# Moving one tile's QKV projection, squares and rotation per group into the feed-forward phase, between the up and down projections

A Trainium2 kernel in raw Bass, reviewed for correctness before it was run.

## The reference

~~~python
import numpy as np
import jax
import jax.numpy as jnp
def _softmax(x, axis=-1):
    return jax.nn.softmax(x, axis=axis)
def _gelu(x):
    return jax.nn.gelu(x, approximate=True)
def _silu(x):
    return jax.nn.silu(x)
def _sigmoid(x):
    return jax.nn.sigmoid(x)
def _layernorm(x, axis=-1, eps=1e-05):
    m = jnp.mean(x, axis=axis, keepdims=True)
    v = jnp.var(x, axis=axis, keepdims=True)
    return (x - m) / jnp.sqrt(v + eps)
def _scatter_add(tgt, idx, src, axis=0):
    return tgt.at[idx].add(src)
def _segment_sum(src, seg, n):
    return jax.ops.segment_sum(src, seg, n)
kernel_name = 'mk_sandwich_d1_jaxref_r8_98fb61'
def setup_inputs(seed: int=0):
    np.random.seed(seed)
    _w = jnp.asarray
    def _L0_attn_setup():
        import jax, jax.numpy as jnp
        import numpy as np
        def log_g(x):
            return jnp.where(x >= 0.0, jnp.log(jax.nn.relu(x) + 0.5), -jax.nn.softplus(-x))
        def _reference_tuple_inner(x, W_hg, W_out):
            H = W_hg.shape[0] // 2
            hg = jnp.einsum('btd,hd->bth', x, W_hg)
            hidden, gate = (hg[..., :H], hg[..., H:])
            log_coeffs = -jax.nn.softplus(gate)
            log_values = -jax.nn.softplus(-gate) + log_g(hidden)
            def combine(p1, p2):
                logA1, logB1 = p1
                logA2, logB2 = p2
                return (logA2 + logA1, jnp.logaddexp(logA2 + logB1, logB2))
            logA, logB = jax.lax.associative_scan(combine, (log_coeffs, log_values), axis=1)
            h = jnp.exp(logB)
            h_n = h[:, -1:]
            out = jnp.einsum('bth,oh->bto', h, W_out)
            return (out, h_n)
        key = jax.random.key(seed)
        k_x, k_w1, k_w2 = jax.random.split(key, 3)
        B, T, D_in, H, D_out = (4, 512, 128, 128, 128)
        x = jax.random.normal(k_x, (B, T, D_in), dtype=jnp.float32)
        W_hg = jax.random.normal(k_w1, (2 * H, D_in), dtype=jnp.float32) / np.sqrt(D_in)
        W_out = jax.random.normal(k_w2, (D_out, H), dtype=jnp.float32) / np.sqrt(H)
        return {'x': x, 'W_hg': W_hg, 'W_out': W_out}
    _L0_attn_in = _L0_attn_setup()
    def _L0_ffn_setup():
        import jax, jax.numpy as jnp
        import numpy as np
        DIM = 128
        DEPTH = 2
        HEADS = 8
        DIM_HEAD = 64
        WINDOW = 64
        INNER = HEADS * DIM_HEAD
        HID = int(DIM * 4 * 2 / 3)
        B, N = (2, 1024)
        QK_SCALE = 8.0
        def shift_token(t):
            t1, t2 = jnp.split(t, 2, axis=-1)
            t2 = jnp.pad(t2, ((0, 0), (1, 0), (0, 0)))[:, :-1]
            return jnp.concatenate([t1, t2], axis=-1)
        def l2norm(t):
            return t / jnp.clip(jnp.linalg.norm(t, axis=-1, keepdims=True), 1e-12)
        def rotate_half(x):
            x1, x2 = jnp.split(x, 2, axis=-1)
            return jnp.concatenate([-x2, x1], axis=-1)
        def rotary_xpos(q, k):
            n = q.shape[-2]
            half_idx = jnp.arange(0, DIM_HEAD, 2, dtype=jnp.float32)
            inv_freq = 1.0 / 10000.0 ** (half_idx / DIM_HEAD)
            t = jnp.arange(n, dtype=jnp.float32)
            freqs = t[:, None] * inv_freq[None, :]
            freqs = jnp.concatenate([freqs, freqs], axis=-1)
            base = (half_idx + 0.4 * DIM_HEAD) / (1.4 * DIM_HEAD)
            power = (t - n // 2) / float(WINDOW // 2)
            scale = base[None, :] ** power[:, None]
            scale = jnp.concatenate([scale, scale], axis=-1)
            cos, sin = (jnp.cos(freqs), jnp.sin(freqs))
            q = q * cos * scale + rotate_half(q) * sin * scale
            k = k * cos / scale + rotate_half(k) * sin / scale
            return (q, k)
        def local_attention(q, k, v):
            b, h, n, d = q.shape
            w = n // WINDOW
            bq = q.reshape(b, h, w, WINDOW, d) * QK_SCALE
            bk = k.reshape(b, h, w, WINDOW, d)
            bv = v.reshape(b, h, w, WINDOW, d)
            def look_around(t):
                p = jnp.pad(t, ((0, 0), (0, 0), (1, 0), (0, 0), (0, 0)))
                return jnp.concatenate([p[:, :, :w], p[:, :, 1:]], axis=3)
            bk, bv = (look_around(bk), look_around(bv))
            bt = jnp.arange(n).reshape(w, WINDOW)
            btp = jnp.pad(bt, ((1, 0), (0, 0)), constant_values=-1)
            btk = jnp.concatenate([btp[:w], btp[1:]], axis=1)
            sim = jnp.einsum('bhwid,bhwjd->bhwij', bq, bk)
            i = bt[:, :, None]
            j = btk[:, None, :]
            mask = (i < j) | (i > j + WINDOW) | (j == -1)
            sim = jnp.where(mask, -jnp.finfo(sim.dtype).max, sim)
            attn = jax.nn.softmax(sim, axis=-1)
            out = jnp.einsum('bhwij,bhwjd->bhwid', attn, bv)
            return out.reshape(b, h, n, d)
        def _layer(x, wqkv, qs, ksc, wo, lg, lb, w1, b1, w2, b2):
            b, n, _ = x.shape
            h = shift_token(x)
            qkv = h @ wqkv
            q, k, v = jnp.split(qkv, 3, axis=-1)
            to_heads = lambda t: t.reshape(b, n, HEADS, DIM_HEAD).transpose(0, 2, 1, 3)
            q, k, v = (to_heads(q), to_heads(k), to_heads(v))
            q = l2norm(q) * qs
            k = l2norm(k) * ksc
            q, k = rotary_xpos(q, k)
            o = local_attention(q, k, v)
            o = o.transpose(0, 2, 1, 3).reshape(b, n, INNER)
            x = x + o @ wo
            h = shift_token(x)
            mu = h.mean(-1, keepdims=True)
            var = h.var(-1, keepdims=True)
            h = (h - mu) / jnp.sqrt(var + 1e-05) * lg + lb
            h = h @ w1 + b1
            a, g = jnp.split(h, 2, axis=-1)
            h = a * jax.nn.gelu(g, approximate=False)
            x = x + h @ w2 + b2
            return x
        key = jax.random.key(seed)
        ks = jax.random.split(key, 6)
        return {'x': jax.random.normal(ks[0], (B, N, DIM), jnp.float32), 'wqkv': jax.random.normal(ks[1], (DEPTH, DIM, 3 * INNER), jnp.float32) * 0.02, 'q_scale': jnp.ones((DEPTH, DIM_HEAD), jnp.float32), 'k_scale': jnp.ones((DEPTH, DIM_HEAD), jnp.float32), 'wo': jax.random.normal(ks[2], (DEPTH, INNER, DIM), jnp.float32) * 0.02, 'ln_g': jnp.ones((DEPTH, DIM), jnp.float32), 'ln_b': jnp.zeros((DEPTH, DIM), jnp.float32), 'w1': jax.random.normal(ks[3], (DEPTH, DIM, 2 * HID), jnp.float32) * 0.02, 'b1': jnp.zeros((DEPTH, 2 * HID), jnp.float32), 'w2': jax.random.normal(ks[4], (DEPTH, HID, DIM), jnp.float32) * 0.02, 'b2': jnp.zeros((DEPTH, DIM), jnp.float32)}
    _L0_ffn_in = _L0_ffn_setup()
    _d = {'L0_attn_x': _L0_attn_in['x'], 'L0_attn_W_hg': _L0_attn_in['W_hg'], 'L0_attn_W_out': _L0_attn_in['W_out'], 'L0_ffn_wqkv': _L0_ffn_in['wqkv'], 'L0_ffn_q_scale': _L0_ffn_in['q_scale'], 'L0_ffn_k_scale': _L0_ffn_in['k_scale'], 'L0_ffn_wo': _L0_ffn_in['wo'], 'L0_ffn_ln_g': _L0_ffn_in['ln_g'], 'L0_ffn_ln_b': _L0_ffn_in['ln_b'], 'L0_ffn_w1': _L0_ffn_in['w1'], 'L0_ffn_b1': _L0_ffn_in['b1'], 'L0_ffn_w2': _L0_ffn_in['w2'], 'L0_ffn_b2': _L0_ffn_in['b2']}
    _x0 = _d['L0_attn_x']
    _d['L0_attn_x'] = jax.random.normal(jax.random.fold_in(jax.random.key(seed), 1), (1, 2048, 128), dtype=_x0.dtype)
    del _x0
    return _d
def reference(L0_attn_x, L0_attn_W_hg, L0_attn_W_out, L0_ffn_wqkv, L0_ffn_q_scale, L0_ffn_k_scale, L0_ffn_wo, L0_ffn_ln_g, L0_ffn_ln_b, L0_ffn_w1, L0_ffn_b1, L0_ffn_w2, L0_ffn_b2):
    def _L0_attn_ref(x, W_hg, W_out):
        import jax, jax.numpy as jnp
        import numpy as np
        def log_g(x):
            return jnp.where(x >= 0.0, jnp.log(jax.nn.relu(x) + 0.5), -jax.nn.softplus(-x))
        def _reference_tuple_inner(x, W_hg, W_out):
            H = W_hg.shape[0] // 2
            hg = jnp.einsum('btd,hd->bth', x, W_hg)
            hidden, gate = (hg[..., :H], hg[..., H:])
            log_coeffs = -jax.nn.softplus(gate)
            log_values = -jax.nn.softplus(-gate) + log_g(hidden)
            def combine(p1, p2):
                logA1, logB1 = p1
                logA2, logB2 = p2
                return (logA2 + logA1, jnp.logaddexp(logA2 + logB1, logB2))
            logA, logB = jax.lax.associative_scan(combine, (log_coeffs, log_values), axis=1)
            h = jnp.exp(logB)
            h_n = h[:, -1:]
            out = jnp.einsum('bth,oh->bto', h, W_out)
            return (out, h_n)
        return _reference_tuple_inner(x, W_hg, W_out)[0]
    def _L0_ffn_ref(x, wqkv, q_scale, k_scale, wo, ln_g, ln_b, w1, b1, w2, b2):
        import jax, jax.numpy as jnp
        import numpy as np
        DIM = 128
        DEPTH = 2
        HEADS = 8
        DIM_HEAD = 64
        WINDOW = 64
        INNER = HEADS * DIM_HEAD
        HID = int(DIM * 4 * 2 / 3)
        B, N = (2, 1024)
        QK_SCALE = 8.0
        def shift_token(t):
            t1, t2 = jnp.split(t, 2, axis=-1)
            t2 = jnp.pad(t2, ((0, 0), (1, 0), (0, 0)))[:, :-1]
            return jnp.concatenate([t1, t2], axis=-1)
        def l2norm(t):
            return t / jnp.clip(jnp.linalg.norm(t, axis=-1, keepdims=True), 1e-12)
        def rotate_half(x):
            x1, x2 = jnp.split(x, 2, axis=-1)
            return jnp.concatenate([-x2, x1], axis=-1)
        def rotary_xpos(q, k):
            n = q.shape[-2]
            half_idx = jnp.arange(0, DIM_HEAD, 2, dtype=jnp.float32)
            inv_freq = 1.0 / 10000.0 ** (half_idx / DIM_HEAD)
            t = jnp.arange(n, dtype=jnp.float32)
            freqs = t[:, None] * inv_freq[None, :]
            freqs = jnp.concatenate([freqs, freqs], axis=-1)
            base = (half_idx + 0.4 * DIM_HEAD) / (1.4 * DIM_HEAD)
            power = (t - n // 2) / float(WINDOW // 2)
            scale = base[None, :] ** power[:, None]
            scale = jnp.concatenate([scale, scale], axis=-1)
            cos, sin = (jnp.cos(freqs), jnp.sin(freqs))
            q = q * cos * scale + rotate_half(q) * sin * scale
            k = k * cos / scale + rotate_half(k) * sin / scale
            return (q, k)
        def local_attention(q, k, v):
            b, h, n, d = q.shape
            w = n // WINDOW
            bq = q.reshape(b, h, w, WINDOW, d) * QK_SCALE
            bk = k.reshape(b, h, w, WINDOW, d)
            bv = v.reshape(b, h, w, WINDOW, d)
            def look_around(t):
                p = jnp.pad(t, ((0, 0), (0, 0), (1, 0), (0, 0), (0, 0)))
                return jnp.concatenate([p[:, :, :w], p[:, :, 1:]], axis=3)
            bk, bv = (look_around(bk), look_around(bv))
            bt = jnp.arange(n).reshape(w, WINDOW)
            btp = jnp.pad(bt, ((1, 0), (0, 0)), constant_values=-1)
            btk = jnp.concatenate([btp[:w], btp[1:]], axis=1)
            sim = jnp.einsum('bhwid,bhwjd->bhwij', bq, bk)
            i = bt[:, :, None]
            j = btk[:, None, :]
            mask = (i < j) | (i > j + WINDOW) | (j == -1)
            sim = jnp.where(mask, -jnp.finfo(sim.dtype).max, sim)
            attn = jax.nn.softmax(sim, axis=-1)
            out = jnp.einsum('bhwij,bhwjd->bhwid', attn, bv)
            return out.reshape(b, h, n, d)
        def _layer(x, wqkv, qs, ksc, wo, lg, lb, w1, b1, w2, b2):
            b, n, _ = x.shape
            h = shift_token(x)
            qkv = h @ wqkv
            q, k, v = jnp.split(qkv, 3, axis=-1)
            to_heads = lambda t: t.reshape(b, n, HEADS, DIM_HEAD).transpose(0, 2, 1, 3)
            q, k, v = (to_heads(q), to_heads(k), to_heads(v))
            q = l2norm(q) * qs
            k = l2norm(k) * ksc
            q, k = rotary_xpos(q, k)
            o = local_attention(q, k, v)
            o = o.transpose(0, 2, 1, 3).reshape(b, n, INNER)
            x = x + o @ wo
            h = shift_token(x)
            mu = h.mean(-1, keepdims=True)
            var = h.var(-1, keepdims=True)
            h = (h - mu) / jnp.sqrt(var + 1e-05) * lg + lb
            h = h @ w1 + b1
            a, g = jnp.split(h, 2, axis=-1)
            h = a * jax.nn.gelu(g, approximate=False)
            x = x + h @ w2 + b2
            return x
        for l in range(DEPTH):
            x = _layer(x, wqkv[l], q_scale[l], k_scale[l], wo[l], ln_g[l], ln_b[l], w1[l], b1[l], w2[l], b2[l])
        return x
    x = L0_attn_x
    x = x + _layernorm(_L0_attn_ref(_layernorm(x, axis=-1), L0_attn_W_hg, L0_attn_W_out), axis=-1)
    x = x + _layernorm(_L0_ffn_ref(_layernorm(x, axis=-1), L0_ffn_wqkv, L0_ffn_q_scale, L0_ffn_k_scale, L0_ffn_wo, L0_ffn_ln_g, L0_ffn_ln_b, L0_ffn_w1, L0_ffn_b1, L0_ffn_w2, L0_ffn_b2), axis=-1)
    return x
_drawn_inputs = setup_inputs
def setup_inputs(seed=0):
    import zlib
    import numpy as np
    out = dict(_drawn_inputs(seed))
    spreads = {'L0_ffn_q_scale': (1.0, 0.6),
     'L0_ffn_k_scale': (1.0, 0.6),
     'L0_ffn_ln_g': (1.0, 0.6),
     'L0_ffn_ln_b': (0.0, 0.8),
     'L0_ffn_b1': (0.0, 0.8),
     'L0_ffn_b2': (0.0, 0.8)}
    factors = {'L0_ffn_w1': 7.473, 'L0_ffn_w2': 7.205}
    for name, (base, spread) in spreads.items():
        noise = np.random.default_rng([zlib.crc32(name.encode()), seed]).standard_normal(out[name].shape)
        drawn = base * np.exp(spread * noise) if base else spread * noise
        out[name] = jnp.asarray(drawn.astype(out[name].dtype))
    for name, factor in factors.items():
        out[name] = (out[name] * factor).astype(out[name].dtype)
    return out
~~~

## The kernel before

This version passed the check below.

Parts that the change does not touch are left out, as marked.

~~~python
from contextlib import ExitStack
import numpy as np
import concourse.bass as bass
from concourse import mybir
F32 = mybir.dt.float32
F32R = mybir.dt.float32r
BF16 = mybir.dt.bfloat16
I32 = mybir.dt.int32
ALU = mybir.AluOpType
ACT = mybir.ActivationFunctionType
AX = mybir.AxisListType
P = 128
DIM = 128
N = 2048
HEADS, DH, WINDOW = 8, 64, 64
INNER = HEADS * DH
PAIRS = HEADS // 2
HID = int(DIM * 4 * 2 / 3)
DEPTH = 2
TILES = N // P
GT = 4
GROUPS = TILES // GT
GTOK = GT * P
LAST = DEPTH * GROUPS
CHUNKS = [(0, 128), (128, 128), (256, HID - 256)]
TAIL = HID - 256
TABW = 4 * DH
MASKED = -1.0e30
LN_EPS = 1e-5
NORM_FLOOR = 1e-24
RSQRT_SEED = 0x5F3759DF
CHAIN = {0: 5, 1: 6}
# ... lines 33 to 52 left out
def sandwich_kernel(nc, x, w_hg_t, w_out_t, wqkv, wo, ln_g, ln_b, w1, b1, w2, b2,
                    tables, head_scales, consts, out):
    ctx = ExitStack()
    with ctx:
        def sb(name, shape, dt=F32):
            return ctx.enter_context(nc.sbuf_tensor(name, shape, dt))
        def sem(name):
            return ctx.enter_context(nc.semaphore(name))
        group_in = nc.dram_tensor("group_in", (LAST, 1 + GTOK, DIM), F32, kind="Internal").ap()
# ... lines 62 to 133 left out
        bank = [ctx.enter_context(nc.psum_tensor(f"bank{i}", [P, 512], F32)) for i in range(4)]
        upper = ctx.enter_context(nc.psum_tensor("upper", [P, 4, 512], F32))
# ... lines 136 to 179 left out
        h2t_done, h2t_saved, h2_split = sem("h2t_done"), sem("h2t_saved"), sem("h2_split")
        up_done, gelu_done, gated_done = sem("up_done"), sem("gelu_done"), sem("gated_done")
        down_done, y_read, y_ready = sem("down_done"), sem("y_read"), sem("y_ready")
        out_ready, stored = sem("out_ready"), sem("stored")
        FIRST_LAYER = 32 * GROUPS
# ... lines 185 to 188 left out
        def need(eng, s, value):
            if isinstance(value, int) and value <= 0:
                return
            eng.wait_ge(s, value)
            if eng.engine == mybir.EngineType.SP and not isinstance(value, int):
                settle(eng)
        def settle(eng):
            eng.sem_inc(settled[eng.engine.name], 1)
        class At:
            def __init__(self, G, j, back, layer):
                n = j + 3 - back
                self.t = GT * G + n
                self.slot, self.par, self.group = n % GT, n % 2, G + n // GT
                if isinstance(self.t, int):
                    self.valid = 0 <= self.t < DEPTH * TILES
                    self.layer = self.t // TILES
                    self.first = self.t % TILES == 0
                else:
                    self.valid, self.layer, self.first = True, layer, False
        def passes(eng, body, steps=None):
            body(-1, 0)
            body(0, 0)
            for layer in range(DEPTH):
                G0, G1 = GROUPS * layer + 1, GROUPS * (layer + 1) - 1
                if steps:
# ... lines 214 to 240 left out
        def low_pieces(l):
            big = [(wqkv_lo[l], wqkv_raw[l], wqkv_hi[l], slice(n * INNER, (n + 1) * INNER)) for n in range(3)]
            return big + [(w1_lo[l], w1_raw[l], w1_hi[l], slice(n * HID, (n + 1) * HID)) for n in range(2)]
        PIECES = 5
        @block.sync
        def _(sp):
# ... lines 247 to 250 left out
            sp.dma_start(w_out_sb[:, :], w_out_t).then_inc(w_mix_in, 16)
            for l in range(DEPTH):
                sp.dma_start(wqkv_raw[l][:, :], wqkv[l]).then_inc(w_big_in[l], 16)
                sp.dma_start(w1_raw[l][:, :], w1[l]).then_inc(w_big_in[l], 16)
            sp.dma_start(tab_raw[:, :, :], tables[0]).then_inc(tab_in, 16)
            sp.dma_start(head_scale[:, :], head_scales[0:1].broadcast_to([P, TABW])).then_inc(tab_in, 16)
            for l in range(DEPTH):
                sp.dma_start(wo_sb[l][:, :, :], wo[l].rearrange("(c p) d -> p c d", p=P)).then_inc(w_ffn_in, 16)
                sp.dma_start(w2_sb[l][:, 0:2, :], w2[l][0:256].rearrange("(c p) d -> p c d", p=P)).then_inc(w_ffn_in, 16)
# ... lines 260 to 263 left out
                for part in range(2):
                    for c, (c0, cn) in enumerate(CHUNKS):
                        src = b1[l][part * HID + c0:part * HID + c0 + cn].rearrange("(p a) -> p a", a=1)
                        sp.dma_start(b1_sb[l][0:cn, 3 * part + c:3 * part + c + 1], src).then_inc(w_ffn_in, 16)
# ... lines 268 to 297 left out
            def store(F, layer):
                if layer == 0:
                    need(sp, y_ready, F + 1)
                    sp.dma_start(tiles_of(group_in[F + GROUPS, 1:1 + GTOK, :]), y[:, :, :]).then_inc(stored, 16)
                    if not (isinstance(F, int) and F == GROUPS - 1):
                        sp.dma_start(group_in[F + GROUPS + 1, 0:1, :], y[P - 1:P, GT - 1, :]).then_inc(stored, 16)
                else:
# ... lines 305 to 307 left out
            def store_mixed(g):
                sp.dma_start(tiles_of(group_in[g, 1:1 + GTOK, :]), group_tiles(normed, g)).then_inc(xf_stored, 16)
                if not (isinstance(g, int) and g == GROUPS - 1):
                    src = normed[P - 1:P, GT * g + GT - 1, :]
                    sp.dma_start(group_in[g + 1, 0:1, :], src).then_inc(xf_stored, 16)
# ... lines 313 to 325 left out
            def body(G, layer):
                number = isinstance(G, int)
                for j in range(GT):
                    cur = At(G, j, 0, layer)
                    if j == 0 and not (number and not 0 <= G < LAST - 1):
                        load_tables(G + 1)
                        if layer == 0 or (number and G <= GROUPS):
# ... lines 333 to 335 left out
                        load_group(G + 1)
                    ffn = j == 0 and not (number and G < 1)
                    if ffn:
                        load_h2(G - 1)
                    if cur.valid and not (number and cur.t < GT):
                        load_residual(cur.group, cur.slot)
                    if cur.valid:
# ... lines 343 to 346 left out
                    if ffn:
                        load_carry(G - 1)
                        if number and G == LAST:
                            store(LAST - 2, DEPTH - 1)
                if not (number and (G < 1 or G == LAST - 1)):
                    store(G - 1, (G - 1) // GROUPS if number else layer)
            passes(sp, body)
            sp.wait_ge(stored, FIRST_LAYER + 16 * GROUPS)
        @block.gpsimd
        def _(pool):
# ... lines 357 to 382 left out
            def norm_roots(t):
                pool.wait_ge(ss_ready, t + 1)
                settle(pool)
                pool.tensor_scalar(floored[:, 0:2 * HEADS], ss[:, :], NORM_FLOOR, None, ALU.max).then_inc(ss_floored, 1)
# ... lines 387 to 394 left out
            def body(G, layer):
                number = isinstance(G, int)
                for j in range(GT):
                    cur = At(G, j, 0, layer)
                    t = cur.t
                    if cur.valid:
                        pool.wait_ge(q_rot, 2 * (t + 1))
                        pool.wait_ge(k_rot, 2 * (t + 1))
                        need(pool, kt_done, t - 1)
                        pool.tensor_tensor(rot[cur.par][:, :, 0:32], rot_cos[:, :, 0:32], rot_sin[:, :, 32:64], ALU.add).then_inc(rot_added, 1)
                        pool.tensor_tensor(rot[cur.par][:, :, 32:64], rot_cos[:, :, 32:64], rot_sin[:, :, 0:32], ALU.add).then_inc(rot_added, 1)
                    if not (number and not 0 <= G < LAST - 1):
                        scale_table(G + 1, j)
                    if cur.valid:
                        norm_roots(t)
                    if j == 1 and not (number and G < 1):
                        deviation_roots(G, h2_var, h2_floored, h2_dev)
                    if j == 3 and (G > GROUPS if number else layer == DEPTH - 1):
                        deviation_roots(G - GROUPS, y_var, y_floored, y_dev)
                    if cur.valid:
# ... lines 415 to 419 left out
                    if number and G == 0:
                        low_part(j)
                        if j == GT - 1:
                            low_part(GT)
                    if cur.valid and cur.slot == 0 and not (number and G < 0):
                        pool.wait_ge(k_saved, t)
                        pool.wait_ge(s_done, 2 * (t - GT + 1))
# ... lines 427 to 429 left out
                        else:
                            pool.tensor_copy(k_t[:, :, 0:WINDOW], k_t[:, :, GTOK:GTOK + WINDOW]).then_inc(k_carried, 1)
                    if j == 3 and (G > GROUPS if number else layer == DEPTH - 1):
                        g = G - 1 - GROUPS
                        pool.wait_ge(y_normed, g + 1)
                        pool.tensor_tensor(y_out[:, :, :], y_out[:, :, :], group_tiles(x_in, g), ALU.add).then_inc(out_ready, 1)
            passes(pool, body)
        W_IN = 16 * DEPTH * 12
        @block.tensor
        def _(pe):
# ... lines 440 to 450 left out
            def mixer_project(g):
                pe.wait_ge(xnt_hi, g + 1)
                need(pe, sig_done, 3 * g)
                need(pe, hidden_read, g)
                for n, b in enumerate((q_bank, k_bank)):
                    cols = slice(n * P, (n + 1) * P)
                    product3(b[:, :], w_hg_hi[:, cols], act_t_hi[:, :], w_hg_lo[:, cols], act_t_lo[:, :],
# ... lines 458 to 485 left out
            def transpose_qk(a):
                pe.wait_ge(rot_scaled, a.t + 1)
                for half, (b, ready) in enumerate(((qt_bank, qt_done), (kt_bank, kt_done))):
                    for p in range(PAIRS):
                        h = half * HEADS + 2 * p
                        last = pe.transpose(b[:, p * P:(p + 1) * P], rot[a.par][:, h:h + 2, :].rearrange("p h d -> p (h d)"), ident)
                    last.then_inc(ready, 1)
            def transpose_o(a):
                pe.wait_ge(o_ready, a.t + 1)
# ... lines 495 to 497 left out
                last.then_inc(ot_done, 1)
            def project_qkv(a):
                pe.wait_ge(ht_hi, a.group + 1)
                pe.wait_ge(ht_lo, a.group + 1)
                need(pe, q_rot, 2 * a.t)
                need(pe, k_rot, 2 * a.t)
                need(pe, squared, 2 * a.t)
                tok = slice(a.slot * P, (a.slot + 1) * P)
                for n, (b, ready) in enumerate(((q_bank, q_done), (k_bank, k_done), (v_bank, v_done))):
                    w = slice(n * INNER, (n + 1) * INNER)
                    if n == 2:
                        need(pe, v_saved, a.t)
                        need(pe, o_ready, a.t - 2)
                    product3(b[:, :], act_t_hi[:, tok], wqkv_hi[a.layer][:, w],
                             act_t_lo[:, tok], wqkv_lo[a.layer][:, w]).then_inc(ready, 1)
            def transpose_probs(a, half):
                pe.wait_ge(exp_done, 2 * a.t + 1 + half)
                for h in range(4 * half, 4 * half + 4):
                    last = pe.transpose(pt_bank[half][:, (h % 4) * P:(h % 4 + 1) * P], probs[:, h, :], ident)
                last.then_inc(pt_done, 1)
            def project_out(a):
# ... lines 519 to 523 left out
            def scores(a):
# ... lines 525 to 529 left out
                for low in (0, 64):
                    for half in range(2):
                        rows = slice(64 * half, 64 * half + 64)
                        pe.matmul(s_bank[half][low:low + 64, :], ident_bf[rows, rows],
                                  mask_bf[1 if a.first and low == 0 else 0][rows, :], start=True, stop=True)
                for p in range(PAIRS):
                    for low in (0, 64):
                        for half in range(2):
                            rows = slice(64 * half, 64 * half + 64)
                            at = a.slot * P + low
                            last = pe.matmul(s_bank[half][low:low + 64, p * P:(p + 1) * P], q_t[rows, p, low:low + 64],
                                             k_t[rows, p, at:at + P], start=False, stop=True, skip_group_check=True)
                            if p == PAIRS - 1 and low == 64:
                                last.then_inc(s_done, 1)
            def mix_values(a):
                pe.wait_ge(pt_saved0, a.t + 1)
                pe.wait_ge(pt_saved1, a.t + 1)
                pe.wait_ge(v_mid_in[a.slot], 32 * (a.group + 1))
                need(pe, o_ready, a.t)
                pe.wait_ge(v_saved, min(a.t + 3, DEPTH * TILES) if isinstance(a.t, int) else a.t + 3)
                for h in range(HEADS):
                    head = 2 * (h % PAIRS) + h // PAIRS
                    cols = slice(head * DH, (head + 1) * DH)
                    for low, v in ((0, v_mid[a.slot]), (64, v_tok[a.slot])):
                        last = pe.matmul(o_bank[low:low + 64, cols], probs_t[:, h, low:low + 64], v[:, cols],
                                         start=True, stop=True)
                last.then_inc(pv_done, 1)
            def transpose_h2(F):
                pe.wait_ge(h2_ready, F + 1)
                for k in range(GT):
                    last = pe.transpose(h2t_bank[:, k * P:(k + 1) * P], h2[:, k, :], ident)
                last.then_inc(h2t_done, 1)
            def feed_forward(F, layer, t_now):
                taken = min(t_now, DEPTH * TILES) if isinstance(F, int) else t_now
                pe.wait_ge(h2t_saved, 2 * F + 1)
                for c, (c0, cn) in enumerate(CHUNKS):
                    if c == 1:
                        pe.wait_ge(q_rot, 2 * taken)
                        pe.wait_ge(k_rot, 2 * taken)
                        pe.wait_ge(squared, 2 * taken)
                    if c == 2:
                        pe.wait_ge(ot_saved, min(t_now - 3, DEPTH * TILES) if isinstance(F, int) else t_now - 3)
                        pe.wait_ge(xa_ready, min(t_now - 4, DEPTH * TILES) if isinstance(F, int) else t_now - 4)
                        pe.wait_ge(o_ready, min(t_now - 2, DEPTH * TILES) if isinstance(F, int) else t_now - 2)
                    for part, b in enumerate(up_bank[c]):
                        w = slice(part * HID + c0, part * HID + c0 + cn)
                        last = product3(b[0:cn, :], w1_hi[layer][:, w], h2_hi[:, :], w1_lo[layer][:, w], h2_lo[:, :],
                                        (h2_split, F + 1) if c == 0 and part == 0 else None)
                    last.then_inc(up_done, 1)
                for c, (c0, cn) in enumerate(CHUNKS):
                    pe.wait_ge(gated_done, 3 * F + c + 1)
                    for k in range(GT):
                        rows = cn + 1 if c == 2 else cn
                        last = pe.matmul(y_bank[:, k * P:(k + 1) * P], gated[0:rows, c, k * P:(k + 1) * P],
                                         w2_sb[layer][0:rows, c, :], start=(c == 0 and k == 0), stop=(c == 2),
                                         skip_group_check=True)
                last.then_inc(down_done, 1)
            pe.wait_ge(init_done, 5)
            pe.wait_ge(const_bf, 3)
            pe.wait_ge(w_ffn_in, W_IN)
            pe.wait_ge(low_split, PIECES)
            transpose_inputs(0)
            def body(G, layer):
                number = isinstance(G, int)
                if number and G == GROUPS - 1:
                    pe.wait_ge(w_high, 2 * DEPTH)
                    pe.wait_ge(w_split, PIECES)
                for j in range(GT):
                    cur, prev, mid, done, after = (At(G, j, back, layer) for back in range(5))
                    ffn = j == 2 and not (number and G < 1)
                    if cur.valid:
                        project_qkv(cur)
                    if after.valid:
                        project_out(after)
                    if mid.valid:
                        transpose_probs(mid, 0)
                        transpose_probs(mid, 1)
                    if prev.valid:
                        if j == 3:
                            pe.wait_ge(y_read, G + 1)
                        transpose_qk(prev)
                    if done.valid:
                        transpose_o(done)
                    if mid.valid:
                        mix_values(mid)
                    if prev.valid:
                        pe.wait_ge(q_saved, prev.t + 1)
                        pe.wait_ge(k_saved, prev.t + 1)
                    if j == 0 and not (number and not 0 <= G < LAST - 1):
                        transpose_inputs(G + 1)
                    if ffn:
                        transpose_h2(G - 1)
                    if prev.valid:
                        scores(prev)
                    if ffn:
                        feed_forward(G - 1, (G - 1) // GROUPS if number else layer, cur.t + 1 if not number
                                     else min(cur.t + 1, DEPTH * TILES + 4))
            passes(pe, body)
        @block.scalar
        def _(act):
            act.wait_ge(w_mix_in, 32)
            act.copy(w_hg_hi[:, :], w_hg_raw[:, :]).then_inc(w_mix_high, 1)
            def high_parts(l):
                act.wait_ge(w_big_in[l], 32)
                act.copy(wqkv_hi[l][:, :], wqkv_raw[l][:, :]).then_inc(w_high, 1)
                act.copy(w1_hi[l][:, :], w1_raw[l][:, :]).then_inc(w_high, 1)
            def mixer(g):
                act.wait_ge(xnt_done, g + 1)
                need(act, hg_done, 2 * g)
                act.copy(act_t_hi[:, :], qt_bank[:, :]).then_inc(xnt_hi, 1)
                act.wait_ge(hg_done, 2 * g + 2)
                need(act, scan_done, g)
                act.activation(sig_hidden[:, :], q_bank[:, :], ACT.Sigmoid).then_inc(sig_done, 1)
                act.activation(sig_gate[:, :], k_bank[:, :], ACT.Sigmoid).then_inc(sig_done, 1)
                act.activation(coef_a[:, :], k_bank[:, :], ACT.Sigmoid, scale=-1.0).then_inc(sig_done, 1)
            def constants():
                act.wait_ge(consts_in, 16)
                act.copy(ident_bf[:, :], ident).then_inc(const_bf, 1)
                for n, m in enumerate(mask_bf):
                    src = const[:, (n + 1) * P:(n + 2) * P]
                    act.copy(m[:, :].rearrange("p (h k) -> p h k", h=GT),
# ... lines 651 to 666 left out
                group_normalise(g, lambda k: mix_out[:, g, k * P:(k + 1) * P]).then_inc(mix_act, 1)
            def save_inputs(G):
                act.wait_ge(ht_done, G + 1)
                need(act, v_done, GT * G)
                act.copy(act_t_hi[:, :], ht_bank[:, :]).then_inc(ht_hi, 1)
            save_inputs(0)
            act.wait_ge(shift_ready, 2)
            for g in range(1, GROUPS):
                group_normalise(g, lambda k: x_in[:, GT * g + k, :]).then_inc(xf_ready, 1)
            def exponentials(a, half):
                act.wait_ge(max_ready, 2 * a.t + 1 + half)
                if half == 0:
                    need(act, pt_done, 2 * a.t)
                    need(act, o_ready, a.t - 1)
                for h in range(4 * half, 4 * half + 4):
                    last = act.activation(probs[:, h, :], s_bank[half][:, (h % 4) * P:(h % 4 + 1) * P], ACT.Exp,
                                          bias=neg_max[a.par][:, h:h + 1], accum_out=row_sum[a.par][:, h:h + 1])
                last.then_inc(exp_done, 1)
            def body(G, layer):
                number = isinstance(G, int)
                for j in range(GT):
                    cur, prev, mid, done = (At(G, j, back, layer) for back in range(4))
                    if mid.valid:
                        exponentials(mid, 0)
                        exponentials(mid, 1)
                    if cur.valid:
                        act.wait_ge(v_done, cur.t + 1)
                        need(act, pv_done, cur.t - 3)
                        if not (number and cur.t < GT):
                            moved = At(G, j, 3, layer)
                            act.wait_ge(v_mid_in[moved.slot], 32 * (moved.group + 1))
                        act.copy(v_tok[cur.slot][:, :], v_bank[:, :]).then_inc(v_saved, 1)
                        need(act, ss_ready, cur.t)
                        for n, (b, read) in enumerate(((q_bank, q_rot), (k_bank, k_rot))):
                            act.wait_ge(read, 2 * (cur.t + 1))
                            act.activation(sq[:, n * INNER:(n + 1) * INNER], b[:, :], ACT.Square).then_inc(squared, 1)
                    if mid.valid:
                        act.wait_ge(pt_done, 2 * mid.t + 1)
                        need(act, pv_done, mid.t)
                        act.copy(probs_t[:, 0:4, :], pt_bank[0][:, :].rearrange("p (h t) -> p h t", h=4)).then_inc(pt_saved0, 1)
                        if j == 1:
                            act.wait_ge(pt_done, 2 * mid.t + 2)
                            act.copy(probs_t[:, 4:8, :], pt_bank[1][:, :].rearrange("p (h t) -> p h t", h=4)).then_inc(pt_saved1, 1)
                    if prev.valid:
                        act.wait_ge(qt_done, prev.t + 1)
                        need(act, s_done, 2 * prev.t)
                        act.copy(q_t[:, :, :], qt_bank[:, :].rearrange("p (c t) -> p c t", c=PAIRS)).then_inc(q_saved, 1)
                        act.wait_ge(kt_done, prev.t + 1)
                        if prev.slot == GT - 1:
                            act.wait_ge(k_carried, prev.group + 1)
                        act.copy(k_t[:, :, WINDOW + prev.slot * P:WINDOW + (prev.slot + 1) * P],
                                 kt_bank[:, :].rearrange("p (c t) -> p c t", c=PAIRS)).then_inc(k_saved, 1)
                    if done.valid:
                        act.wait_ge(ot_done, done.t + 1)
                        need(act, wo_done, done.t)
                        act.copy(o_t[:, :, :], misc_bank[:, :].rearrange("p (c t) -> p c t", c=4)).then_inc(ot_saved, 1)
                    if j == 0 and not (number and not 0 <= G < LAST - 1):
                        save_inputs(G + 1)
                    if j == 2 and not (number and G < 1):
                        F = G - 1
                        l = F // GROUPS if number else layer
                        act.wait_ge(h2t_done, F + 1)
                        for dst in (h2_hi, h2_t):
                            act.activation(dst[:, :], h2t_bank[:, :], ACT.Identity, bias=lngb[l][:, 1:2],
                                           scale=lngb[l][:, 0:1]).then_inc(h2t_saved, 1)
                        for c, (c0, cn) in enumerate(CHUNKS):
                            act.wait_ge(up_done, 3 * F + c + 1)
                            act.activation(gelu_g[0:cn, c, :], up_bank[c][1][0:cn, :], ACT.Gelu,
                                           bias=b1_sb[l][0:cn, 3 + c:4 + c]).then_inc(gelu_done, 1)
            passes(act, body)
        @block.vector
        def _(dve):
            steps = Steps(dve, dve_chain)
            link = steps.link
            def newton_seed(cols):
                steps.catch_up()
                steps.mark(dve.tensor_scalar(rn[:, cols].bitcast(I32), nw_x[:, cols].bitcast(I32), -0.5,
                                               float(RSQRT_SEED - 2 ** 30 - 2 ** 22), ALU.mult, ALU.add))
            def cubic_round(cols):
                steps.catch_up()
                link(dve.tensor_tensor(nw_t[:, cols], rn[:, cols], rn[:, cols], ALU.mult))
                link(dve.tensor_tensor(nw_t[:, cols], nw_t[:, cols], nw_x[:, cols], ALU.mult))
                link(dve.scalar_tensor_tensor(nw_t[:, cols], nw_t[:, cols], 5 / 3, nw_t[:, cols], ALU.add, ALU.mult))
                steps.mark(dve.scalar_tensor_tensor(rn[:, cols], nw_t[:, cols], 1.25, rn[:, cols], ALU.add, ALU.mult))
            def newton_square(cols):
                steps.catch_up()
                steps.mark(dve.scalar_tensor_tensor(nw_t[:, cols], rn[:, cols], 27 / 8, rn[:, cols], ALU.mult, ALU.mult))
            def newton_product(cols):
# ... lines 755 to 797 left out
            def mixer_values(g):
                dve.wait_ge(sig_done, 3 * g + 3)
                link(dve.tensor_scalar(sig_hidden[:, :], sig_hidden[:, :], 0.5, None, ALU.min))
                dve.scalar_tensor_tensor(value_b[:, :], q_bank[:, :], 0.0, sig_hidden[:, :], ALU.max, ALU.add).then_inc(hidden_read, 1)
            def mixer_scan(g, carry):
                dve.wait_ge(hidden_read, g + 1)
# ... lines 804 to 835 left out
            link(last)
            ahead, spare = GROUPS - 1, GROUPS
            inverse_deviations(0, ahead)
            group_shift(1, ahead)
            group_normalise(0, out_of(0)).then_inc(mix_done, 1)
            dve.wait_ge(mixed, GROUPS)
            group_stats(ahead, out_of(ahead))
            dve.wait_ge(x1_ready, 1)
            link(group_stats(spare, tile_of(0)))
            inverse_deviations(ahead, spare + 1)
            group_normalise(0, tile_of(0), at=spare).then_inc(xf_ready, 1)
            group_normalise(ahead, out_of(ahead)).then_inc(mix_done, 1)
            for g in range(1, GROUPS):
                dve.wait_ge(x1_ready, g + 1)
# ... lines 850 to 857 left out
            split_inputs(0)
            def rotate(a):
                dve.wait_ge(tab_ready, a.t + 1)
                need(dve, rot_added, 2 * a.t)
                for n, (b, ready, done) in enumerate(((q_bank, q_done, q_rot), (k_bank, k_done, k_rot))):
                    dve.wait_ge(ready, a.t + 1)
                    src = b[:, :].rearrange("p (h d) -> p h d", h=HEADS)
                    for m, dst in enumerate((rot_cos, rot_sin)):
                        table = tab[:, a.slot, (2 * n + m) * DH:(2 * n + m + 1) * DH]
                        dve.tensor_tensor(dst[:, n * HEADS:(n + 1) * HEADS, :], src,
                                          table.unsqueeze(1).broadcast_to([P, HEADS, DH]), ALU.mult).then_inc(done, 1)
            def sum_squares(a):
                dve.wait_ge(squared, 2 * (a.t + 1))
                need(dve, ss_floored, a.t)
                dve.tensor_reduce(ss[:, :], sq[:, :].rearrange("p (h d) -> p h d", h=2 * HEADS), AX.X, ALU.add).then_inc(ss_ready, 1)
            def variances(src, done):
                settle(dve)
# ... lines 875 to 880 left out
                last.then_inc(done, 1)
            def normalise_tiles(dst, src, ready, n):
                dve.wait_ge(ready, n)
                for k in range(GT):
                    col = 2 * HEADS + k
# ... lines 886 to 892 left out
            def add_residual(a):
# ... lines 894 to 899 left out
                dve.tensor_tensor(dst, misc_bank[:, 0:DIM], x_res[:, a.slot, :], ALU.add).then_inc(xa_ready, 1)
            def row_max(a, half):
                dve.wait_ge(s_done, 2 * a.t + 1 + half)
                need(dve, exp_done, 2 * (a.t - 1))
                src = s_bank[half][:, :].rearrange("p (h k) -> p h k", h=4)
                dve.tensor_reduce(neg_max[a.par][:, 4 * half:4 * half + 4], src, AX.X, ALU.max, negate=True).then_inc(max_ready, 1)
            def invert_sums(a):
                dve.wait_ge(exp_done, 2 * a.t + 2)
# ... lines 908 to 918 left out
            def gate(F, layer, c, cn):
                dve.wait_ge(gelu_done, 3 * F + c + 1)
                dve.scalar_tensor_tensor(gated[0:cn, c, :], up_bank[c][0][0:cn, :], b1_sb[layer][0:cn, c:c + 1],
                                         gelu_g[0:cn, c, :], ALU.add, ALU.mult).then_inc(gated_done, 1)
            def place_early(G):
                if not (isinstance(G, int) and G >= LAST):
                    dve.wait_ge(xa_ready, GT * G + 2)
                    dve.tensor_copy(x_attn[:, 1:3, :], x_early[:, :, :]).then_inc(early_moved, 1)
# ... lines 927 to 933 left out
                dve.wait_ge(carry_in, 16 * (F + 1))
                place_early(F + 1)
                if layer == 0:
                    dve.nop().then_inc(y_ready, 1)
            def body(G, layer):
                number = isinstance(G, int)
                for j in range(GT):
                    cur, prev, mid, done, after = (At(G, j, back, layer) for back in range(5))
                    norm, ffn = (j == n and not (number and G < 1) for n in (1, 2))
                    final = j == 3 and (GROUPS < G != LAST - 1 if number else layer == DEPTH - 1)
                    if mid.valid and j != 3:
                        row_max(mid, 0)
                    if done.valid and j != 3:
                        invert_sums(done)
                    if done.valid and j != 3:
                        divide_o(done)
                    if mid.valid and j != 3:
                        row_max(mid, 1)
                    if cur.valid:
                        rotate(cur)
                    if after.valid:
                        add_residual(after)
                    if j == 0 and number and G == LAST:
                        variances(y, y_var)
                        dve.wait_ge(stored, FIRST_LAYER + 16 * (LAST - 2 - GROUPS))
                        normalise_tiles(y_out, y, y_dev, LAST - 1 - GROUPS).then_inc(y_normed, 1)
                    if mid.valid and j != 1:
                        save_probs(mid)
                    if ffn:
                        normalise_tiles(h2, h2, h2_dev, G).then_inc(h2_ready, 1)
                    if cur.valid:
                        sum_squares(cur)
                    if norm:
                        dve.wait_ge(h2_in, 64 * G)
                        variances(h2, h2_var)
                    if final:
                        variances(y, y_var)
                        need(dve, stored, FIRST_LAYER + 16 * (G - 1 - GROUPS))
                        normalise_tiles(y_out, y, y_dev, G - GROUPS).then_inc(y_normed, 1)
                    if j == 0 and not (number and not 0 <= G < LAST - 1):
                        split_inputs(G + 1)
                    if ffn:
                        split_h2(G - 1)
                    if j == 2:
                        if mid.valid:
                            invert_sums(mid)
                            divide_o(mid)
                        for half in range(2):
                            if prev.valid:
                                row_max(prev, half)
                    if ffn:
                        l = (G - 1) // GROUPS if number else layer
                        for c, (c0, cn) in enumerate(CHUNKS):
                            gate(G - 1, l, c, cn)
                        finish_group(G - 1, l)
                    elif j == 2 and number and G == 0:
                        dve.nop().then_inc(y_read, 1)
                        place_early(0)
            passes(dve, body, steps)
def kernel(L0_attn_x, L0_attn_W_hg, L0_attn_W_out, L0_ffn_wqkv, L0_ffn_q_scale, L0_ffn_k_scale, L0_ffn_wo,
           L0_ffn_ln_g, L0_ffn_ln_b, L0_ffn_w1, L0_ffn_b1, L0_ffn_w2, L0_ffn_b2):
    import concourse.bacc as bacc
    from concourse.bass_utils import run_bass_kernel_spmd
    tables = np.tile(rotary_tables().reshape(GROUPS, GT, P, TABW).transpose(0, 2, 1, 3), (DEPTH, 1, 1, 1))
    q_s, k_s = np.asarray(L0_ffn_q_scale), np.asarray(L0_ffn_k_scale)
    head_scales = np.repeat(np.concatenate([q_s, q_s, k_s, k_s], axis=1), GROUPS, axis=0)
    arrays = {
        "x": np.asarray(L0_attn_x).reshape(N, DIM),
        "w_hg_t": np.asarray(L0_attn_W_hg).T,
        "w_out_t": np.asarray(L0_attn_W_out).T,
        "wqkv": L0_ffn_wqkv, "wo": L0_ffn_wo,
        "ln_g": L0_ffn_ln_g, "ln_b": L0_ffn_ln_b, "w1": L0_ffn_w1, "b1": L0_ffn_b1, "w2": L0_ffn_w2,
        "b2": L0_ffn_b2, "tables": tables, "head_scales": head_scales, "consts": constant_block(),
# ... lines 1007 to 1009 left out
    args = [nc.dram_tensor(k, a.shape, mybir.dt.from_np(a.dtype), kind="ExternalInput").ap() for k, a in arrays.items()]
    out = nc.dram_tensor("out", (N, DIM), F32, kind="ExternalOutput").ap()
# ... lines 1012 to 1015 left out
~~~

## The change

In every group that has a feed-forward, the QKV projection of the tile due at step 3 is issued at the end of step 2, between the up-projection and the down-projection. The PE then has useful matmuls to run while VectorE finishes the gating. ScalarE takes that tile's squares right after the last GELU, and VectorE rotates it right after the last gate. Step 3 skips the work already done, and the square code moves into a helper that takes the semaphores to wait on.

~~~diff
--- before.py
+++ after.py
@@ -558,9 +558,9 @@
                 pe.wait_ge(h2_ready, F + 1)
                 for k in range(GT):
                     last = pe.transpose(h2t_bank[:, k * P:(k + 1) * P], h2[:, k, :], ident)
                 last.then_inc(h2t_done, 1)
-            def feed_forward(F, layer, t_now):
+            def feed_forward(F, layer, t_now, ahead):
                 taken = min(t_now, DEPTH * TILES) if isinstance(F, int) else t_now
                 pe.wait_ge(h2t_saved, 2 * F + 1)
                 for c, (c0, cn) in enumerate(CHUNKS):
                     if c == 1:
@@ -575,8 +575,12 @@
                         w = slice(part * HID + c0, part * HID + c0 + cn)
                         last = product3(b[0:cn, :], w1_hi[layer][:, w], h2_hi[:, :], w1_lo[layer][:, w], h2_lo[:, :],
                                         (h2_split, F + 1) if c == 0 and part == 0 else None)
                     last.then_inc(up_done, 1)
+                if ahead.valid:
+                    pe.wait_ge(gated_done, 3 * F + 2)
+                    pe.wait_ge(gelu_done, 3 * F + 3)
+                    project_qkv(ahead)
                 for c, (c0, cn) in enumerate(CHUNKS):
                     pe.wait_ge(gated_done, 3 * F + c + 1)
                     for k in range(GT):
                         rows = cn + 1 if c == 2 else cn
@@ -596,9 +600,9 @@
                     pe.wait_ge(w_split, PIECES)
                 for j in range(GT):
                     cur, prev, mid, done, after = (At(G, j, back, layer) for back in range(5))
                     ffn = j == 2 and not (number and G < 1)
-                    if cur.valid:
+                    if cur.valid and not (j == 3 and not (number and G < 1)):
                         project_qkv(cur)
                     if after.valid:
                         project_out(after)
                     if mid.valid:
@@ -622,9 +626,9 @@
                     if prev.valid:
                         scores(prev)
                     if ffn:
                         feed_forward(G - 1, (G - 1) // GROUPS if number else layer, cur.t + 1 if not number
-                                     else min(cur.t + 1, DEPTH * TILES + 4))
+                                     else min(cur.t + 1, DEPTH * TILES + 4), At(G, 3, 0, layer))
             passes(pe, body)
         @block.scalar
         def _(act):
             act.wait_ge(w_mix_in, 32)
@@ -681,26 +685,30 @@
                 for h in range(4 * half, 4 * half + 4):
                     last = act.activation(probs[:, h, :], s_bank[half][:, (h % 4) * P:(h % 4 + 1) * P], ACT.Exp,
                                           bias=neg_max[a.par][:, h:h + 1], accum_out=row_sum[a.par][:, h:h + 1])
                 last.then_inc(exp_done, 1)
+            def squares(a, ready, n):
+                need(act, ss_ready, a.t)
+                for half, (b, s) in enumerate(zip((q_bank, k_bank), ready)):
+                    act.wait_ge(s, n)
+                    act.activation(sq[:, half * INNER:(half + 1) * INNER], b[:, :], ACT.Square).then_inc(squared, 1)
             def body(G, layer):
                 number = isinstance(G, int)
                 for j in range(GT):
                     cur, prev, mid, done = (At(G, j, back, layer) for back in range(4))
                     if mid.valid:
                         exponentials(mid, 0)
                         exponentials(mid, 1)
+                    early = j == 3 and not (number and G < 1)
                     if cur.valid:
                         act.wait_ge(v_done, cur.t + 1)
                         need(act, pv_done, cur.t - 3)
                         if not (number and cur.t < GT):
                             moved = At(G, j, 3, layer)
                             act.wait_ge(v_mid_in[moved.slot], 32 * (moved.group + 1))
                         act.copy(v_tok[cur.slot][:, :], v_bank[:, :]).then_inc(v_saved, 1)
-                        need(act, ss_ready, cur.t)
-                        for n, (b, read) in enumerate(((q_bank, q_rot), (k_bank, k_rot))):
-                            act.wait_ge(read, 2 * (cur.t + 1))
-                            act.activation(sq[:, n * INNER:(n + 1) * INNER], b[:, :], ACT.Square).then_inc(squared, 1)
+                        if not early:
+                            squares(cur, (q_rot, k_rot), 2 * (cur.t + 1))
                     if mid.valid:
                         act.wait_ge(pt_done, 2 * mid.t + 1)
                         need(act, pv_done, mid.t)
                         act.copy(probs_t[:, 0:4, :], pt_bank[0][:, :].rearrange("p (h t) -> p h t", h=4)).then_inc(pt_saved0, 1)
@@ -732,8 +740,11 @@
                         for c, (c0, cn) in enumerate(CHUNKS):
                             act.wait_ge(up_done, 3 * F + c + 1)
                             act.activation(gelu_g[0:cn, c, :], up_bank[c][1][0:cn, :], ACT.Gelu,
                                            bias=b1_sb[l][0:cn, 3 + c:4 + c]).then_inc(gelu_done, 1)
+                        ahead = At(G, 3, 0, layer)
+                        if ahead.valid:
+                            squares(ahead, (q_done, k_done), ahead.t + 1)
             passes(act, body)
         @block.vector
         def _(dve):
             steps = Steps(dve, dve_chain)
@@ -948,9 +959,9 @@
                     if done.valid and j != 3:
                         divide_o(done)
                     if mid.valid and j != 3:
                         row_max(mid, 1)
-                    if cur.valid:
+                    if cur.valid and not (j == 3 and not (number and G < 1)):
                         rotate(cur)
                     if after.valid:
                         add_residual(after)
                     if j == 0 and number and G == LAST:
@@ -984,8 +995,11 @@
                     if ffn:
                         l = (G - 1) // GROUPS if number else layer
                         for c, (c0, cn) in enumerate(CHUNKS):
                             gate(G - 1, l, c, cn)
+                        ahead = At(G, 3, 0, layer)
+                        if ahead.valid:
+                            rotate(ahead)
                         finish_group(G - 1, l)
                     elif j == 2 and number and G == 0:
                         dve.nop().then_inc(y_read, 1)
                         place_early(0)
~~~

## The check

The check is the build for the chip, then a run in the instruction-level simulator with its race detector on. The run must end, and the outputs must be finite and agree with the reference within bounds. The ways it can end:

A. it passes
B. a data race: two accesses to the same memory (SBUF, PSUM or DRAM) that nothing orders, a PSUM bank conflict among them
C. a semaphore race: a wait that different increments can meet, or an increment or clear that is not ordered with a wait and can change what the wait sees
D. deadlock or hang: instructions wait on each other for ever, whether the build finds the cycle, the simulator stops, or the run times out
E. NaN or inf turns up in an output or on the way
F. wrong values: finite, but they differ from the reference by more than the check allows
G. a read of memory that was never written or still holds another tile's data, or an access out of bounds
H. the build refuses the kernel: no space, an operand or instruction that the hardware rules do not allow, or a check of the builder such as low-precision accumulation
I. the chip stops the program with an error

## The review, before the run

**Indices and trips.** `At(G, 3, 0, layer)` gives t = 4G+6, slot 2, group G+1, which is exactly step 3's `cur`. PE, ScalarE and VectorE all skip step 3 under the condition `j == 3 and not (number and G < 1)`. That matches `ffn` at j == 2, so each tile is projected, squared and rotated once. At G = 6, t = 30 is valid; at G = 7, t = 34 ≥ 32 is not. The order of increments on `q_done`, `squared` and `q_rot` is unchanged.

**PE writes to q_bank, k_bank and v_bank.** The bank map is not shown. The chunk waits imply that `up_bank[1]` is q/k and `up_bank[2]` is misc plus the shared v/o bank.
- The wait `gated_done, 3 * F + 2` covers VectorE's chunk 1 read.
- The wait `gelu_done, 3 * F + 3` covers ScalarE's reads of chunks 1 and 2.
- This is safe if v/o is `up_bank[2][1]`. If it were `[0]`, the V product would race with gate 2. The chosen wait suggests the former.
- Inside `project_qkv`, `v_saved >= a.t`, `squared >= 2*a.t` and `o_ready >= a.t-2` all refer to work finished earlier in step 2; for `o_ready`, `divide_o(mid)` precedes the gates.

**v_bank until step 3.** V stays there until ScalarE's copy. `mix_values` waits `v_saved >= a.t+3` before overwriting it, and VectorE skips `divide_o(done)` at j == 3. Safe.

**Deadlock.**
- PE waits for gate 1 and GELU 2, neither of which needs the new projection.
- `rotate(ahead)` needs `tab_ready >= 4G+7`, which the Pool's step-2 `scale_table(G+1, 2)` should supply.
- It also needs `rot_added >= 2*a.t`, from the Pool's step-2 adds.
- `squares(ahead)` needs `ss_ready >= a.t`, from `sum_squares(cur)` before the gates.
- `finish_group` follows the rotation, and PE issues the down matmuls after the projection. No cycle found.

**SBUF reuse.** `sq` is guarded by `ss_ready`, and `rot_cos`/`rot_sin` by `rot_added`. `act_t_hi`/`act_t_lo` still hold group G+1. Safe.

**ScalarE and VectorE both reading q_bank and k_bank.** This place deserves the least trust.
- The old code squared only after `act.wait_ge(read, 2 * (cur.t + 1))` with `read` = `q_rot`/`k_rot`. Squaring uses nothing that the rotation produces, and PE separately waits for both `q_rot` and `squared` before overwriting. The old wait's visible effect is to keep the two readers apart in one bank.
- The early path calls `squares(ahead, (q_done, k_done), ahead.t + 1)`, so ScalarE starts as soon as PE finishes Q.
- `rotate(ahead)` also waits only for `q_done`/`k_done`, plus `tab_ready` and `rot_added`. It has no wait on `squared`.
- Hence `ACT.Square` on `q_bank` and VectorE's two multiplies from `q_bank` are unordered. The same holds for `k_bank`.

The Trainium skill's "PSUM — Partial Sum Buffer" page says that any two of these engines on one bank and quadrant at once collide, with ScalarE-read against VectorE-read explicitly included.

Timing does not hide it. When GELU 2 completes, VectorE starts gate 2 (512 fp32 columns from PSUM, about 0.65 µs). PE starts three 512-column matmuls, also about 0.65 µs warm. Both then release their readers at nearly the same moment. The square takes roughly 0.57 µs and the two rotation multiplies over 1 µs, so they overlap on `q_bank`. The first exposure is G = 1, tile 10.

Elsewhere in the visible code, ScalarE and VectorE never read the same bank without order: row max precedes exp through `max_ready`, and mixer values follow `sig_done`. So the passing version does not show that the detector tolerates read against read. The remaining doubt is whether it counts a pair of reads as a bank conflict.

**Numerics and shapes.** Operands and arithmetic are the same. If the reads are tolerated, the values are unchanged.

Chances: A 0.26, B 0.63, C 0.02, D 0.04, E 0.01, F 0.01, G 0.01, H 0.01, I 0.01.

Forecast: B

## The result

The version failed with a data race.

~~~text
PsumBankConflict: PSUM bank conflict (core 0): Activation READ(bank0) and the earlier DVE READ(bank0) both use PSUM bank 0, partitions 0-31, and nothing orders them: the earlier instruction is DVE instruction #318 and engine Activation is only synchronized with DVE instructions through #315. Two engines may not access one 2048-byte PSUM bank within the same 32-partition quadrant at the same time, reads included and whether or not their bytes overlap (here partitions 0-127 on DVE and 0-127 on Activation): the bank is one single-ported RAM per partition and the hardware does not arbitrate. On trn2 the NEFF runs to completion and NRT reports TRAINIUM_NC_ERROR_TYPE_PSUM_COLLISION (NRT_EXEC_COMPLETED_WITH_ERR, code 1004), a colliding read can return corrupted data and a colliding Activation or DVE write is mostly dropped; measured for every pairing of a PE write, an Activation read or write and a DVE read or write in one block, clean across quadrants and across banks. Order the two with a semaphore wait, or put them on different banks. (neuron-cc's scheduler fences such pairs, in a pass concourse does not run; Tile serializes the accesses to each PSUM bank.)
Prior Instruction I-5597 : DVE TensorTensor out=[dt.float32@rot_sin_set:[[1024, 128], [1, 512]]] in=[dt.float32@bank0_set:[[512, 128], [1, 512]], dt.float32@tab_set+576:[[1024, 128], [0, 8], [1, 64]]] op=AluOpType.mult  update:S[q_rot]++1
Current Instruction I-4302 : ACT Activation wait:S[q_done]>=R[Activation_tmp_4299] out=[dt.float32@sq_set:[[1024, 128], [1, 512]]] in=[dt.float32@bank0_set:[[512, 128], [1, 512]], 0, 1, 0] func=ActivationFunctionType.Square  update:S[squared]++1
~~~

## The repair

A later version passed the same check. Against the failing version:

~~~diff
--- before.py
+++ after.py
@@ -861,23 +861,25 @@
                 last = group_stats(g, tile_of(g))
             link(last)
             inverse_deviations(1, GROUPS)
             group_shift(1, GROUPS)
             def split_inputs(G):
                 dve.wait_ge(ht_hi, G + 1)
                 need(dve, v_done, GT * G)
                 dve.tensor_tensor(act_t_lo[:, :], ht_bank[:, :], act_t_hi[:, :].bitcast(F32), ALU.subtract).then_inc(ht_lo, 1)
             split_inputs(0)
-            def rotate(a):
+            def rotate(a, after_squares=False):
                 dve.wait_ge(tab_ready, a.t + 1)
                 need(dve, rot_added, 2 * a.t)
                 for n, (b, ready, done) in enumerate(((q_bank, q_done, q_rot), (k_bank, k_done, k_rot))):
                     dve.wait_ge(ready, a.t + 1)
+                    if after_squares:
+                        dve.wait_ge(squared, 2 * a.t + 1 + n)
                     src = b[:, :].rearrange("p (h d) -> p h d", h=HEADS)
                     for m, dst in enumerate((rot_cos, rot_sin)):
                         table = tab[:, a.slot, (2 * n + m) * DH:(2 * n + m + 1) * DH]
                         dve.tensor_tensor(dst[:, n * HEADS:(n + 1) * HEADS, :], src,
                                           table.unsqueeze(1).broadcast_to([P, HEADS, DH]), ALU.mult).then_inc(done, 1)
             def sum_squares(a):
                 dve.wait_ge(squared, 2 * (a.t + 1))
                 need(dve, ss_floored, a.t)
                 dve.tensor_reduce(ss[:, :], sq[:, :].rearrange("p (h d) -> p h d", h=2 * HEADS), AX.X, ALU.add).then_inc(ss_ready, 1)
@@ -992,19 +994,19 @@
                         for half in range(2):
                             if prev.valid:
                                 row_max(prev, half)
                     if ffn:
                         l = (G - 1) // GROUPS if number else layer
                         for c, (c0, cn) in enumerate(CHUNKS):
                             gate(G - 1, l, c, cn)
                         ahead = At(G, 3, 0, layer)
                         if ahead.valid:
-                            rotate(ahead)
+                            rotate(ahead, True)
                         finish_group(G - 1, l)
                     elif j == 2 and number and G == 0:
                         dve.nop().then_inc(y_read, 1)
                         place_early(0)
             passes(dve, body, steps)
 def kernel(L0_attn_x, L0_attn_W_hg, L0_attn_W_out, L0_ffn_wqkv, L0_ffn_q_scale, L0_ffn_k_scale, L0_ffn_wo,
            L0_ffn_ln_g, L0_ffn_ln_b, L0_ffn_w1, L0_ffn_b1, L0_ffn_w2, L0_ffn_b2):
     import concourse.bacc as bacc
     from concourse.bass_utils import run_bass_kernel_spmd
~~~

## Which parts matter

Each of these was run through the same check:

- only the part of the repair at lines 870 to 870 (from `def rotate(a):`) of the failing version: failed with a data race, as before
- the repair without its part at lines 875 to 875 (from `src = b[:, :].rearrange("p (h d) -> p h d", h=HEADS)`) of the failing version: failed with a data race, as before
- the repair without its part at lines 1001 to 1001 (from `rotate(ahead)`) of the failing version: failed with a data race, as before

## Why

**The fault.** Two engines read the same PSUM bank and no semaphore orders them.

ScalarE's side is the new call `squares(ahead, (q_done, k_done), ahead.t + 1)`. For the Q half it waits for `ss_ready` and `q_done`, then runs `ACT.Square` over all of `q_bank`.

VectorE's side is `rotate(ahead)`, placed after the last gate. It waits for `tab_ready`, `rot_added` and `q_done`, then multiplies `q_bank` into `rot_cos` and `rot_sin`. Neither side waits for the other's read of this tile: `ss_ready` does come from VectorE, but the value waited for is reached by the previous tile's `sum_squares`.

The old code ordered them. ScalarE's `act.wait_ge(read, 2 * (cur.t + 1))` used `q_rot` and `k_rot`, so a square started only after both rotation multiplies of that bank. The change replaced those semaphores with `q_done` and `k_done` for the moved tile and put nothing in their place.

**How the message fits.**
- The ScalarE instruction waits on `q_done`, increments `squared` and reads `bank0_set`, so bank 0 is `q_bank`. Its wait value is a register, which places it in the loop copy of the body; the trip is not shown.
- The VectorE instruction writes `rot_sin` and reads the table at offset 576. A table row is `TABW` = 256 elements, and 576 = 2·256 + 64. That is slot 2, `n` = 0, `m` = 1: the sine multiply of Q. `At(G, 3, 0, layer)` has slot (3 + 3) % 4 = 2, so this is the moved tile.
- ScalarE is synchronized with VectorE only through #315, and the conflict is with #318. ScalarE's latest link to VectorE runs through PE: `gated_done, 3 * F + 2`, then the projection, then `q_done`. If #315 is gate 1, then gate 2, the cosine multiply and the sine multiply are #316, #317 and #318. The identification is inferred, but the spacing fits.

**The repair.** `dve.wait_ge(squared, 2 * a.t + 1 + n)` makes VectorE wait for the square of the bank it is about to read. `squared` rises twice per tile, so tile t's Q square is increment 2t+1 and its K square is 2t+2. The waits for `n` = 0 and `n` = 1 match these exactly.

The order is now square first, rotation second. This is a real cure: the two reads of each bank can no longer overlap. It closes no cycle, because `squares(ahead)` no longer waits for the rotation; the repaired version ran to its end and passed.

**Which lines matter.** The part runs show that the wait and `rotate(ahead, True)` are both needed. Without either one, the version failed as before. The signature line alone also failed: it only carries the flag. The flag defaults to `False` so that tiles outside the early path keep the old order. On those tiles ScalarE still waits for the rotation, so making the wait unconditional would leave each engine waiting for the other (not run).

Keeping `(q_rot, k_rot), 2 * (ahead.t + 1)` in the new `squares` call should also restore an order (not run).

**Not settled.** The runs do not show a `k_bank` conflict, though its code has the same gap and the repair covers it. Nor do they say whether the cosine multiply also overlapped the square.

## On a chip

Yes, whenever the two reads overlap in time. The Trainium skill's "PSUM — Partial Sum Buffer" page measured ScalarE-read against VectorE-read on one bank and quadrant as a collision that ends with status 1004 and mostly returns wrong data to the readers. The tool message gives the same status and says that a colliding read can return corrupted data. This kernel itself was not run on a chip.

## The review in hindsight

The review forecast B and named the pair that the tool reported: `ACT.Square` on `q_bank` against VectorE's rotation multiplies from the same bank.

The deciding step was to ask what the removed wait had been for. Squaring uses nothing that the rotation produces, so `act.wait_ge(read, 2 * (cur.t + 1))` could not be a data dependency. PE's separate waits on `q_rot` and `squared` showed that the write-after-read side was covered elsewhere. What remained was bank exclusion, and the review then checked the other side and found no `squared` wait in `rotate`.

It left one doubt, "whether it counts a pair of reads as a bank conflict". It also noted why the earlier pass could not answer that: the visible ScalarE and VectorE readers of a shared bank were all ordered. The message answers it with "reads included".

The stated first exposure, "G = 1, tile 10", is not named in the message, which shows a register-held wait value.

## What to carry to other kernels

When a change swaps one wait for an earlier one, ask what the old wait excluded as well as what data it delivered. A wait with no data behind it may be the only thing keeping two engines off one PSUM bank, where even two reads collide if they meet in one 32-partition quadrant. After moving work, list for each bank every PE write and every ScalarE and VectorE read or write, and find the semaphore that orders each pair on different engines. If the order is reversed for some trips only, as here, make the new wait apply to exactly those trips.
